# A change to a kernel

A Trainium2 kernel in raw Bass. Each change is traced through the code before it is run; then its result is given, and at the end why.

## The inputs

From the reference program:

~~~python
kernel_name = 'mk_lm_tower_d2_tok_ids1024_r4_63945b'
~~~

The reference program's inputs, by name, type and shape:

~~~text
x: int32 [16, 128]
L0_tok_domain_map: int32 [50257]
L0_tok_emb_table: float32 [50257, 256]
L0_tok_W_exp: float32 [8, 32, 256]
L0_tok_W_proj: float32 [8, 256, 32]
L0_attn_W_dq: float32 [128, 256]
L0_attn_W_uq: float32 [256, 128]
L0_attn_W_dkv: float32 [128, 256]
L0_attn_W_uk: float32 [256, 128]
L0_attn_W_uv: float32 [256, 128]
L0_attn_W_o: float32 [256, 256]
L0_ffn_gate_w: float32 [256, 8]
L0_ffn_gate_b: float32 [8]
L0_ffn_expert_w: float32 [8, 256, 256]
L0_ffn_expert_b: float32 [8, 256]
L1_attn_conv_w: float32 [256, 4]
L1_attn_in_w: float32 [64, 256]
L1_attn_in_b: float32 [64]
L1_attn_dt_w: float32 [16, 256]
L1_attn_dt_b: float32 [16]
L1_attn_tr_w: float32 [64, 16]
L1_attn_out_w: float32 [256, 64]
L1_attn_out_b: float32 [256]
L1_ffn_w_gate: float32 [704, 256]
L1_ffn_w_up: float32 [704, 256]
L1_ffn_w_down: float32 [256, 704]
~~~

## The kernel

This version passes the check below. Parts that the changes do not touch are left out, as marked.

~~~python
import concourse.bass as bass
from concourse import mybir
from contextlib import ExitStack
F32 = mybir.dt.float32
BF16 = mybir.dt.bfloat16
I32 = mybir.dt.int32
ALU = mybir.AluOpType
ACT = mybir.ActivationFunctionType
AX = mybir.AxisListType
SEQS = 16
T = 128
D = 256
KD = D // 128
DOMAINS = 8
EXPAND = 32
LATENT = 128
# ... lines 17 to 23 left out
STATE = 64
RANK = 16
TAPS = 4
# ... lines 27 to 32 left out
PAIRS = SEQS // 2
# ... lines 34 to 37 left out
GU_TILES = 2 * INNER // 128
WEIGHT_PIECES = 6
# ... lines 40 to 45 stand in the diff
def tower(nc, ids, domain_map, emb_table, w_expand, w_project, w_dq, w_uqT, w_dq_rows, w_dkv,
          w_uq, w_uk, w_uv, w_oT, gate_w, gate_b, expert_w, expert_b, conv_w, in_wT, in_b, dt_wT,
          dt_b, tr_wT, out_wT, out_b, w_gate, w_up, w_down, out):
    ctx = ExitStack()
    with ctx:
        def sb(name, shape, dt=F32):
            return ctx.enter_context(nc.sbuf_tensor(name, shape, dt))
        def sem(name):
            return ctx.enter_context(nc.semaphore(name))
        def sems(name, count):
            return [sem(f"{name}{k}") for k in range(count)]
# ... lines 57 to 72 left out
        keff_sb = sb("keff_sb", [LATENT, D])
# ... lines 74 to 78 left out
        gateb_sb = sb("gateb_sb", [1, EXPERTS])
        expw_sb = sb("expw_sb", [128, KD, EXPERTS, D])
# ... lines 81 to 87 stand in the diff
        outw_sb = sb("outw_sb", [STATE + 1, D])
        w_raw = sb("w_raw", [128, WEIGHT_PIECES, INNER])
# ... lines 90 to 109 left out
        latT = sb("latT", [LATENT, 2, 2, T])
# ... lines 111 to 126 left out
        wT = sb("wT", [EXPERTS, 2, T])
        acc = sb("acc", [T, 2, D])
# ... lines 129 to 134 stand in the diff
        rstd = sb("rstd", [T, 4, 2, 1])
        proj_all = sb("proj_all", [STATE, T, SEQS])
        drive = sb("drive", [STATE, T, SEQS])
        gated_all = probs[0:STATE, 1].rearrange("p h q -> p (h q)").rearrange("p (t s) -> p t s", s=SEQS)
        u_now = sb("u_now", [STATE, SEQS])
        stT = sb("stT", [STATE + 1, 2, T])
# ... lines 141 to 151 left out
        psum = ctx.enter_context(nc.psum_tensor("psum", [128, 8, 512], F32))
        pq = psum[:, 0:4, :]
        pback = [psum[:, 4 + u, :] for u in (0, 1)]
        pfront = [psum[:, 6 + u, :] for u in (0, 1)]
# ... lines 156 to 158 left out
        ids_loaded = sem("ids_loaded")
        a_weights, a_rest = sem("a_weights"), sem("a_rest")
        b_weights = sem("b_weights")
        gathered = sems("gathered", 3)
        stored = sems("stored", 2)
        turned = sems("turned", 3)
        pool_set = sem("pool_set")
        dve_set = sem("dve_set")
        route_step = sem("route_step")
        prep_pe = sem("prep_pe")
        prep_copied = sem("prep_copied")
        wt_pe = sem("wt_pe")
        wt_copied = sem("wt_copied")
        base_copied = sem("base_copied")
        baseT_done, xT_ready = sem("baseT_done"), sem("xT_ready")
        expand_done, masked = sem("expand_done"), sem("masked")
        maskT_done, eT_ready = sem("maskT_done"), sem("eT_ready")
        proj_done, h1_done = sem("proj_done"), sem("h1_done")
        ln_stats, ln_aggr = sems("ln_stats", 4), sems("ln_aggr", 4)
        ln_eps, ln_rstd, ln_norm = sems("ln_eps", 4), sems("ln_rstd", 4), sems("ln_norm", 4)
        xnT_done, nT_ready = sem("xnT_done"), sem("nT_ready")
        lat_done, lat_ready = sem("lat_done"), sem("lat_ready")
        q_done, q_ready = sem("q_done"), sem("q_ready")
        k_done, k_ready = sem("k_done"), sem("k_ready")
        v_done, v_ready = sem("v_done"), sem("v_ready")
        s_done, s_max, p_ready = sems("s_done", 4), sems("s_max", 4), sems("p_ready", 4)
        pt_done, pt_ready = sems("pt_done", 4), sems("pt_ready", 4)
        yT_ready, yT_back = sem("yT_ready"), sem("yT_back")
        y_done, y_rsum, y_scaled, h2_done = sem("y_done"), sem("y_rsum"), sem("y_scaled"), sem("h2_done")
        xn2T_done, n2T_ready = sem("xn2T_done"), sem("n2T_ready")
        gate_done, gate_max, gate_exp = sem("gate_done"), sem("gate_max"), sem("gate_exp")
        gate_step = sems("gate_step", 5)
        w_ready = sem("w_ready")
        wT_done, wT_ready, bias_done = sem("wT_done"), sem("wT_ready"), sem("bias_done")
        moe_done, moe_read = sems("moe_done", 4), sems("moe_read", 4)
# ... lines 194 to 201 stand in the diff
        qx = sems("qx", 9)
        xqT_done, xqT_ready = sem("xqT_done"), sem("xqT_ready")
        gu_done, sil_gate, hm_ready = sem("gu_done"), sem("sil_gate"), sem("hm_ready")
        qh = sems("qh", 9)
        hqT_done, hqT_ready = sems("hqT_done", 2), sems("hqT_ready", 2)
        down_done, res_ready = sem("down_done"), sem("res_ready")
        block = ctx.enter_context(nc.Block())
        CONSTANTS = 5 + DOMAINS
        def wait(eng, s, value):
            if isinstance(value, int) and value <= 0:
                return
            eng.wait_ge(s, value)
        def wait_apart(eng, s, value):
            if not isinstance(value, int):
                eng.wait_ge(s, 1)
            eng.wait_ge(s, value)
        def counts(eng, i):
            if isinstance(i, int):
                return 2 * i, [2 * i + 1, 2 * i + 2]
            return eng.snap(2 * i), [eng.snap(2 * i + 1), eng.snap(2 * i + 2)]
        def count(eng, i, u, ahead=0):
            return 2 * i + u + ahead + 1 if isinstance(i, int) else eng.snap(2 * i + (u + ahead + 1))
        AHEAD = 40
        def steps_beside(j):
# ... lines 226 to 241 stand in the diff
            (wdq_sb[:], w_dq.rearrange("(k p) n -> p k n", p=128)),
            (wdkv_sb[:], w_dkv.rearrange("(k p) n -> p k n", p=128)),
# ... lines 244 to 249 left out
            (gatew_sb[:], gate_w.rearrange("(k p) n -> p k n", p=128)),
            (gateb_sb[:], gate_b),
# ... lines 252 to 258 stand in the diff
            (outw_sb[0:STATE, :], out_wT),
            (outw_sb[STATE:, :], out_b),
# ... lines 261 to 290 left out
        def _(pool):
# ... lines 292 to 314 left out
            def rstd_of(k, u, n):
                pool.wait_ge(ln_aggr[k], n)
                pool.tensor_tensor(rstd[:, k, u, :], meanvar[:, k, u, 1:2], ln_eps_col[:],
                                   ALU.add).then_inc(ln_eps[k], 1)
# ... lines 319 to 325 stand in the diff
                if front:
                    if isinstance(i, int):
                        pool.wait_ge(gathered[i + 1], 64)
                    for u in (0, 1):
                        wait(pool, baseT_done, fbefore)
# ... lines 331 to 336 stand in the diff
                    rstd_of(0, 0, fn[0])
                    rstd_of(0, 1, fn[1])
                if first:
                    gather(3)
                if back:
                    rstd_of(1, 0, n[0])
                if first:
                    gather(4)
                if back:
                    rstd_of(1, 1, n[1])
                    if first:
                        gather(5)
# ... lines 349 to 354 stand in the diff
                    pool.wait_ge(gathered[2], 64 * (PAIRS - 2))
            over_pairs(pool, body)
            def states(j):
                pool.wait_ge(silu_done, STEPS * (j + 1))
                wait(pool, outp_done, j - 1)
                g, p = (x[:, STEPS * j:STEPS * (j + 1), :].rearrange("p t s -> p (t s)") for x in (gated_all, proj_all))
                pool.tensor_tensor(stT[0:STATE, j % 2, :], g, p, ALU.add).then_inc(st_ready, 1)
            def rescale(values, scales, dst, given, n):
                v3, d3 = (x.rearrange("p (b e) -> p b e", e=BLOCK) for x in (values, dst))
                pool.tensor_tensor(d3, v3, scales.unsqueeze(2).to_broadcast(list(v3.shape)),
                                   ALU.mult).then_inc(given, 1)
# ... lines 366 to 396 left out
        def _(pe):
            mm = nc.tensor.matmul
# ... lines 399 to 403 left out
            for k in range(KD):
                last = mm(pback[0][:, 0:D], wuv_sb[:, k, :], woT_sb[:, k, :],
# ... lines 406 to 408 left out
            mm(pfront[1][:, 0:D], uk_prod[:], wdqr_sb[:], start=True, stop=True).then_inc(prep_pe, 1)
            pe.wait_ge(pool_set, CONSTANTS + 3)
            def transposes(bank, src, rows=T, chunks=KD):
                for k in range(chunks):
# ... lines 413 to 420 stand in the diff
                        if u == 0:
                            wait(pe, moe_read[g], before)
                        else:
                            pe.wait_ge(p_ready[g], n[0])
                    if 0 in quarters:
                        pe.wait_ge(q_ready, n[u])
                        pe.wait_ge(k_ready, n[u])
                    for j in range(HPQ):
                        for g in quarters:
                            mm(pq[:, g, j * T:(j + 1) * T], qT[g * GROUP:(g + 1) * GROUP, u, j // 2, :],
                               kT[g * GROUP:(g + 1) * GROUP, u, j % 2, j // 2, :], start=(j == 0),
                               stop=False, skip_group_check=True)
                    for g in quarters:
                        mm(pq[:, g, :], ident_bf[:], causal_bf[:].rearrange("p h q -> p (h q)"),
                           start=False, stop=True, skip_group_check=True).then_inc(s_done[g], 1)
# ... lines 436 to 445 left out
                def attend(u, g):
                    pe.wait_ge(pt_ready[g], n[u])
                    if g == 0:
                        pe.wait_ge(v_ready, n[u])
                        wait(pe, d_stored, before)
# ... lines 451 to 460 left out
                def gate_input(u):
# ... lines 462 to 464 left out
                    transposes(pback[u], n2_tok[:, u, :]).then_inc(xn2T_done, 1)
# ... lines 466 to 472 left out
                def experts(u, g):
# ... lines 474 to 479 left out
                    for k in range(KD):
                        last = mm(pq[:, g, :], n2T[:, u, k, :],
# ... lines 482 to 484 left out
                def gate_transposed(u):
                    pe.wait_ge(w_ready, n[u])
                    nc.tensor.transpose(pback[u][0:EXPERTS, 0:T], g_w[:, u, :], ident[:]).then_inc(wT_done, 1)
                def expert_bias(u):
                    pe.wait_ge(wT_ready, n[u])
                    mm(pback[u][:, 0:D], wT[:, u, :], expb_sb[:], start=True, stop=True).then_inc(bias_done, 1)
# ... lines 491 to 512 stand in the diff
                        last = mm(pfront[u][:, c * T:(c + 1) * T], w[:, c * 128:(c + 1) * 128], x,
                                  start=True, stop=True)
                    last.then_inc(done, 1)
                def values(u):
                    pe.wait_ge(k_ready, fn[u])
                    mm(pfront[u][:, 0:D], latT[:, u, 1, :], veff_sb[:], start=True, stop=True).then_inc(v_done, 1)
                def compress(u):
                    pe.wait_ge(nT_ready, fn[u])
                    for c, w in enumerate((wdq_sb, wdkv_sb)):
# ... lines 522 to 531 left out
                def masked_transposed(u):
                    pe.wait_ge(masked, fn[u])
                    transposes(pfront[u], e_tok[:, u, :]).then_inc(maskT_done, 1)
# ... lines 535 to 540 left out
                if front:
                    for u in (0, 1):
                        pe.wait_ge(base_copied, fn[u])
                        wait(pe, v_ready, later(pe, fbefore, u - 1))
                        transposes(pfront[u], x_tok[:, u, :]).then_inc(baseT_done, 1)
                if back:
                    scores(0, range(QUARTERS))
                def weights_transposed(job):
# ... lines 549 to 553 left out
                    bank = pfront[job % 2]
                    if job < GU_JOBS:
                        tiles = range(2 * job, min(2 * job + 2, GU_TILES))
                        for x, m in enumerate(tiles):
                            for k in range(KD):
                                at = (k * len(tiles) + x) * 128
                                last = nc.tensor.transpose(bank[:, at:at + 128],
                                                           wgu_raw[:, m, k * 128:(k + 1) * 128], ident[:])
                    else:
                        for x in (0, 1):
                            k = 2 * (job - GU_JOBS) + x
                            rows = min(128, INNER - 128 * k)
                            for m in range(KD):
                                at = x * D + m * 128
                                last = nc.tensor.transpose(bank[0:rows, at:at + 128],
                                                           wd_raw[:, m, k * 128:k * 128 + rows], ident[:])
# ... lines 570 to 575 stand in the diff
                    scores(1, (0, 1))
                if front:
                    expand(1)
                if not front:
# ... lines 580 to 585 stand in the diff
                    probs_transposed(0, 0)
                if front:
# ... lines 588 to 617 left out
                if front:
                    for u in (0, 1):
                        pe.wait_ge(ln_norm[0], fn[u])
                        transposes(pfront[u], n_tok[:, u, :]).then_inc(xnT_done, 1)
# ... lines 622 to 629 left out
                if back:
# ... lines 631 to 643 left out
                    experts(1, 2)
                    gate_transposed(1)
# ... lines 646 to 673 stand in the diff
            pe.wait_ge(moe_read[3], SEQS)
            pe.wait_ge(d_stored, SEQS)
            pe.wait_ge(wt_copied, WEIGHT_JOBS)
            def outp(j):
# ... lines 678 to 680 left out
                mm(poutp, stT[:, j % 2, :], outw_sb[:], start=True, stop=True).then_inc(outp_done, 1)
# ... lines 682 to 731 left out
        def _(act):
# ... lines 733 to 735 left out
            copy(uk_prod[:], pfront[0][:, 0:LATENT], prep_copied)
            act.wait_ge(prep_pe, 2)
            copy(veff_sb[:], pback[0][:, 0:D], prep_copied)
            def by_chunk(dst, src):
                copy(dst.rearrange("l (c g x) -> l c g x", c=KD, x=GROUP),
                     src.rearrange("l (g c x) -> l c g x", c=KD, x=GROUP), prep_copied)
            by_chunk(wuqT_sb, wuqT_raw)
# ... lines 743 to 750 stand in the diff
                    if g == 0:
                        wait(act, pt_done[3], before)
                    for j in range(HPQ):
                        h = HPQ * g + j
                        last = nc.scalar.activation(probs[:, u, h, :], pq[:, g, j * T:(j + 1) * T], ACT.Exp,
                                                    bias=neg_max[:, u, h:h + 1])
# ... lines 757 to 761 left out
                def gate_input(u):
                    act.wait_ge(xn2T_done, n[u])
                    copy(n2T[:, u].rearrange("p k t -> p (k t)"), pback[u][:, 0:D], n2T_ready)
                def gate(u):
                    act.wait_ge(gate_max, n[u])
                    nc.scalar.activation(g_exp[:, u, :], pback[u][:, 0:EXPERTS], ACT.Exp,
                                         bias=g_small[:, u, 0:1], accum_out=g_small[:, u, 1:2]).then_inc(gate_exp, 1)
                def gate_transposed(u):
                    act.wait_ge(wT_done, n[u])
                    copy(wT[:, u, :], pback[u][0:EXPERTS, 0:T], wT_ready)
# ... lines 772 to 781 stand in the diff
                def keys(u):
                    act.wait_ge(k_done, fn[u])
                    for r in (0, 1):
                        last = nc.scalar.activation(kT[:, u, r].rearrange("p g t -> p (g t)"), pfront[u][:, 0:D],
                                                    ACT.Identity, scale=of_parity[:, r:r + 1])
                    last.then_inc(k_ready, 1)
                def weights_transposed(job):
                    act.wait_ge(wt_pe, job + 1)
                    bank = pfront[job % 2]
# ... lines 791 to 793 left out
                    else:
                        k = 2 * (job - GU_JOBS)
                        if job < WEIGHT_JOBS - 1:
                            copy(wdT[:, k:k + 2, :], bank[:, :].rearrange("p (k n) -> p k n", k=2), wt_copied)
                        else:
                            rows = INNER - 128 * (KI - 1)
                            nc.scalar.activation(wdT[:, k, :], bank[:, 0:D], ACT.Copy)
                            copy(wdT[0:rows, k + 1, :], bank[0:rows, D:2 * D], wt_copied)
                if front:
                    for u in (0, 1):
                        act.wait_ge(baseT_done, fn[u])
# ... lines 805 to 810 stand in the diff
                    exps(1, 0)
                    exps(1, 1)
# ... lines 813 to 853 left out
                if back:
                    gate_input(0)
                    gate(0)
                    gate_transposed(0)
                    gate_input(1)
# ... lines 859 to 878 stand in the diff
                    act.wait_ge(d_stored, SEQS)
                wait(act, u_ready, t)
                nc.scalar.activation(gated_all[:, t, :], u_now[:], ACT.Silu).then_inc(silu_done, 1)
# ... lines 882 to 884 left out
            def sizes(values, dst, steps, n):
                act.wait_ge(steps[4], n)
                nc.scalar.activation(dst, values, ACT.Abs, scale=MAGIC).then_inc(steps[5], 1)
# ... lines 888 to 938 left out
        def _(dve):
            V = nc.vector
            def fp4(k, src, tmp, size, sc, steps, n):
# ... lines 942 to 946 left out
                if k > 0:
                    dve.wait_ge(steps[k - 1], n)
                if k == 0:
                    V.tensor_reduce(sc[:, 0, :], s3, AX.X, ALU.max, apply_absolute_value=True).then_inc(steps[0], 1)
                elif k == 1:
                    V.tensor_scalar(sc[:, 1, :], sc[:, 0, :], -1.0 / 6.0, -1e-12, ALU.mult,
                                    ALU.min).then_inc(steps[1], 1)
                elif k == 2:
                    V.tensor_scalar(sc[:, 0, :], sc[:, 1, :], -TIE_DOWN, None, ALU.mult).then_inc(steps[2], 1)
                elif k == 3:
                    V.reciprocal(sc[:, 2, :], sc[:, 0, :]).then_inc(steps[3], 1)
                elif k == 4:
                    V.tensor_tensor(t3, s3, per_block(2), ALU.mult).then_inc(steps[4], 1)
                elif k == 6:
                    V.scalar_tensor_tensor(out=tmp, in0=size, scalar=LEAST_SIZE, in1=tmp, op0=ALU.max,
                                           op1=ALU.add).then_inc(steps[6], 1)
                elif k == 7:
                    V.scalar_tensor_tensor(out=tmp, in0=size, scalar=LEAST_SIZE, in1=tmp, op0=ALU.max,
                                           op1=ALU.subtract).then_inc(steps[7], 1)
            V.memset(v_aug[:], 1.0).then_inc(dve_set, 1)
            V.memset(n3T[:], 0.0).then_inc(dve_set, 1)
            V.memset(stT[:], 1.0).then_inc(dve_set, 1)
            V.memset(ones_row[:], 1.0).then_inc(dve_set, 1)
            dve.wait_ge(pool_set, CONSTANTS + 1)
            V.tensor_reduce(head_rows[:], ident[:].rearrange("p (h d) -> p h d", d=HS), AX.X,
                            ALU.add).then_inc(dve_set, 1)
            dve.wait_ge(dve_set, 5)
            V.tensor_reduce(of_parity[:], head_rows[:].rearrange("p (g r) -> p r g", r=2), AX.X,
# ... lines 975 to 990 stand in the diff
                if part == 0:
# ... lines 992 to 994 left out
                V.tensor_tensor(routed[:, a:b, :], dom_f[:, a:b].unsqueeze(2).to_broadcast([T, b - a, DOMAINS]),
                                dom_no[:].unsqueeze(1).to_broadcast([T, b - a, DOMAINS]),
# ... lines 997 to 1007 left out
            def ln_apply(k, u, n, x, dst):
# ... lines 1009 to 1016 stand in the diff
                        dve.wait_ge(s_done[g], n[u])
# ... lines 1018 to 1024 left out
                def attention_out(u):
# ... lines 1026 to 1029 left out
                    V.tensor_tensor(y_tok[:, u, :].rearrange("p (h d) -> p h d", h=HEADS), yv[:, :, 0:HS],
                                    rsum[:, u, :].unsqueeze(2).to_broadcast([T, HEADS, HS]),
                                    ALU.mult).then_inc(y_scaled, 1)
                    dve.wait_ge(y_scaled, n[u])
                    V.tensor_tensor(seq(hidden, i, u), seq(hidden, i, u), y_tok[:, u, :], ALU.add).then_inc(h2_done, 1)
# ... lines 1035 to 1039 left out
                def gate_weights(u):
# ... lines 1041 to 1043 left out
                    V.tensor_scalar(g_prob[:, u, :], g_exp[:, u, :], g_small[:, u, 2:3], None,
                                    ALU.mult).then_inc(gate_step[1], 1)
# ... lines 1046 to 1050 left out
                    V.scalar_tensor_tensor(out=g_small[:, u, 4:5], in0=g_small[:, u, 3:4], scalar=0.0,
                                           in1=g_small[:, u, 3:4], op0=ALU.is_equal,
                                           op1=ALU.add).then_inc(gate_step[3], 1)
# ... lines 1054 to 1056 left out
                    V.tensor_scalar(g_w[:, u, :], g_kept[:, u, :], g_small[:, u, 5:6], None,
                                    ALU.mult).then_inc(w_ready, 1)
                def mix(u):
                    chains = (acc, acc2)
                    dve.wait_ge(w_ready, n[u])
                    for g in range(QUARTERS):
# ... lines 1063 to 1065 left out
                        for x in range(EPQ):
# ... lines 1067 to 1070 left out
                            else:
                                last = V.scalar_tensor_tensor(out=a[:, u, :], in0=p, scalar=g_w[:, u, e:e + 1],
                                                              in1=a[:, u, :], op0=ALU.mult, op1=ALU.add)
                        last.then_inc(moe_read[g], 1)
                    dve.wait_ge(moe_read[QUARTERS - 1], n[u])
                    V.tensor_tensor(acc[:, u, :], acc[:, u, :], acc2[:, u, :], ALU.add).then_inc(mix_step[0], 1)
                    dve.wait_ge(bias_done, n[u])
                    dve.wait_ge(mix_step[0], n[u])
                    V.tensor_tensor(acc[:, u, :], pback[u][:, 0:D], acc[:, u, :], ALU.add).then_inc(mix_step[1], 1)
# ... lines 1080 to 1100 stand in the diff
                                  pfront[u][:, 0:D].rearrange("p (h d) -> p h d", h=HEADS)).then_inc(v_ready, 1)
                def weights(k):
                    if isinstance(i, int):
                        return
                    raw = w_raw[:, bass.ds(i - 1, 1), :].rearrange("p c n -> p (c n)")
                    r3, t3 = (x.rearrange("p (b e) -> p b e", e=BLOCK) for x in (raw, w_tmp))
                    def per_block(c):
                        return w_sc[:, c, :].unsqueeze(2).to_broadcast([128, INNER // BLOCK, BLOCK])
                    if k == 0:
                        dve.wait_ge(b_weights, 16 * len(b_loads))
                    else:
                        dve.wait_ge(w_step, dve.snap(WEIGHT_STEPS * i + (k - WEIGHT_STEPS)))
                    if k == 0:
                        V.tensor_reduce(w_sc[:, 0, :], r3, AX.X, ALU.max,
                                        apply_absolute_value=True).then_inc(w_step, 1)
                    elif k == 1:
                        V.tensor_scalar(w_sc[:, 1, :], w_sc[:, 0, :], 1.0 / 6.0, 1e-12, ALU.mult,
                                        ALU.max).then_inc(w_step, 1)
                    elif k == 2:
                        V.tensor_scalar(w_sc[:, 0, :], w_sc[:, 1, :], TIE_DOWN, None, ALU.mult).then_inc(w_step, 1)
                    elif k == 3:
                        V.reciprocal(w_sc[:, 2, :], w_sc[:, 0, :]).then_inc(w_step, 1)
                    elif k == 4:
                        V.tensor_tensor(t3, r3, per_block(2), ALU.mult).then_inc(w_step, 1)
                    elif k == 5:
                        V.tensor_scalar(w_mag.bitcast(I32), w_tmp.bitcast(I32), EXPONENT_BITS, HALF_BIT,
                                        ALU.bitwise_and, ALU.bitwise_or).then_inc(w_step, 1)
                    elif k == 6:
                        V.tensor_scalar(w_mag, w_mag, 1.5, MAGIC, ALU.max, ALU.mult).then_inc(w_step, 1)
                    elif k == 7:
                        V.tensor_tensor(w_tmp, w_tmp, w_mag, ALU.add).then_inc(w_step, 1)
                    elif k == 8:
                        V.tensor_tensor(w_tmp, w_tmp, w_mag, ALU.subtract).then_inc(w_step, 1)
                    elif k == 9:
                        V.tensor_tensor(r3, t3, per_block(1), ALU.mult).then_inc(w_step, 1)
                if front and isinstance(i, int) and i < 1:
                    route(i + 1)
                def expanded(u):
                    dve.wait_ge(expand_done, fn[u])
                    V.tensor_tensor(e_tok[:, u, :].rearrange("p (n e) -> p n e", n=DOMAINS),
# ... lines 1141 to 1150 stand in the diff
                if front:
# ... lines 1152 to 1162 stand in the diff
                        V.scalar_tensor_tensor(out=seq(hidden, i + 1, u), in0=pfront[u][:, 0:D], scalar=0.1,
                                               in1=seq(hidden, i + 1, u), op0=ALU.mult, op1=ALU.add).then_inc(h1_done, 1)
                        ln_stat(0, u, fn[u], seq(hidden, i + 1, u), h1_done)
                    for u in (0, 1):
# ... lines 1167 to 1195 stand in the diff
                if isinstance(i, int) and i == 0:
                    route(2)
            over_pairs(dve, body)
            dve.wait_ge(d_stored, SEQS)
            def advance(t):
                if t + 1 < T:
                    dve.wait_ge(silu_done, t + 1)
                    V.tensor_tensor(u_now[:], gated_all[:, t, :], drive[:, t, :], ALU.add).then_inc(u_ready, 1)
            def add_outp(j):
# ... lines 1205 to 1207 left out
                V.tensor_tensor(by_time[:, j, :], poutp, by_time[:, j, :], ALU.add).then_inc(h4_done, 1)
# ... lines 1209 to 1220 left out
            def h_product(j):
# ... lines 1222 to 1224 left out
                V.tensor_tensor(hm[:, u, :], sil[:, u, :], pgu[u][:, INNER:2 * INNER],
                                ALU.mult).then_inc(hm_ready, 1)
# ... lines 1227 to 1231 left out
            def result(j):
                dve.wait_ge(down_done, j + 1)
                wait(dve, stored[j % 2], 16 * (j // 2))
                V.tensor_tensor(res[:, j % 2, :], pdown, by_time[:, j, :], ALU.add).then_inc(res_ready, 1)
# ... lines 1236 to 1378 left out
~~~

## The check

Each version is built for the chip and then run in the instruction-level simulator with its race detector on. The run must end, and the outputs must be finite and agree with the reference within bounds. A version can fail by a data race, a semaphore race, a deadlock, NaN or inf, wrong values, a read of memory that it has not written, or a refusal by the build. The simulator fills memory that was never written with NaN and refuses most reads of bytes that still belong to an earlier tile.

## Change 1, to the kernel above

~~~diff
--- before.py
+++ after.py
@@ -40,6 +40,7 @@
 WEIGHT_STEPS = 10
 GU_JOBS = (GU_TILES + 1) // 2
 WEIGHT_JOBS = GU_JOBS + KI // 2
+POOL_STEPS = 2 * TAPS - 1
 STEPS = 8
 TILES = T // STEPS
 TIE_DOWN = 1.0 + 2.0 ** -22
@@ -81,7 +82,7 @@
         expb_sb = sb("expb_sb", [EXPERTS, D])
         convw_sb = sb("convw_sb", [128, KD, TAPS])
         inw_sb = sb("inw_sb", [128, KD, STATE])
-        intap = sb("intap", [128, TAPS, KD, STATE + RANK])
+        dtw_sb = sb("dtw_sb", [128, KD, RANK])
         inb_sb = sb("inb_sb", [STATE, 1])
         dtb_sb = sb("dtb_sb", [STATE + RANK, 1])
         trw_sb = sb("trw_sb", [STATE + RANK, STATE])
@@ -129,6 +130,8 @@
         acc2 = sb("acc2", [T, 2, D])
         n3_tok = sb("n3_tok", [T, 2, D])
         n3T = sb("n3T", [128, 2, KD, TAPS - 1 + T])
+        mixed = sb("mixed", [128, KD, 2, T])
+        tap_prod = sb("tap_prod", [128, TAPS - 1, 2, T])
         dt_act = sb("dt_act", [STATE + RANK, 2, T])
         stats = sb("stats", [T, 4, 2, 6])
         meanvar = sb("meanvar", [T, 4, 2, 2])
@@ -194,8 +197,9 @@
         mix_step = sems("mix_step", 2)
         h3_done = sem("h3_done")
         xn3T_done, n3T_ready = sem("xn3T_done"), sem("n3T_ready")
+        conv_dve, conv_pool, conv_last = sem("conv_dve"), sem("conv_pool"), sems("conv_last", KD)
         in_done, p_stored, dt_ready = sem("in_done"), sem("p_stored"), sem("dt_ready")
-        delta_done, d_stored = sem("delta_done"), sem("d_stored")
+        rank_done, delta_done, d_stored = sem("rank_done"), sem("delta_done"), sem("d_stored")
         silu_done, u_ready = sem("silu_done"), sem("u_ready")
         w_step = sem("w_step")
         st_ready, outp_done, h4_done = sem("st_ready"), sem("outp_done"), sem("h4_done")
@@ -226,16 +230,20 @@
             return range(min(T, AHEAD + STEPS * j), min(T, AHEAD + STEPS * (j + 1)))
         def later(eng, n, by):
             return n + by if isinstance(n, int) else eng.snap(n + by)
+        def sequences(eng, i, n):
+            return 2 * i + n if isinstance(i, int) else eng.snap(2 * i + n)
+        def conv_steps(eng, i, each, m):
+            return each * i + m if isinstance(i, int) else eng.snap(each * i + m)
         def seq(tensor, i, u):
             if isinstance(i, int):
                 return tensor[:, 2 * i + u, :]
             return tensor[:, bass.ds(2 * i + u, 1), :].rearrange("p s d -> p (s d)")
         def over_pairs(eng, body):
-            body(-1, front=True, back=False)
-            body(0, front=True, back=True)
+            body(-1, front=True, back=False, rec=False)
+            body(0, front=True, back=True, rec=False)
             with eng.Fori(1, PAIRS - 1) as i:
-                body(i, front=True, back=True)
-            body(PAIRS - 1, front=False, back=True)
+                body(i, front=True, back=True, rec=True)
+            body(PAIRS - 1, front=False, back=True, rec=True)
         a_loads = [
             (wexp_sb[:], w_expand.rearrange("(k p) n -> p k n", p=128)),
             (wproj_sb[:], w_project.rearrange("(k p) n -> p k n", p=128)),
@@ -252,7 +260,7 @@
             (expb_sb[:], expert_b),
             (convw_sb[:], conv_w.rearrange("(k p) n -> p k n", p=128)),
             (inw_sb[:], in_wT.rearrange("(k p) n -> p k n", p=128)),
-            (intap[:, TAPS - 1, :, STATE:], dt_wT.rearrange("(k p) n -> p k n", p=128)),
+            (dtw_sb[:], dt_wT.rearrange("(k p) n -> p k n", p=128)),
             (inb_sb[:], in_b),
             (dtb_sb[STATE:, :], dt_b),
             (trw_sb[STATE:, :], tr_wT),
@@ -319,7 +327,19 @@
                 pool.wait_ge(ln_eps[k], n)
                 pool.tensor_tensor(rstd[:, k, u, :], rstd[:, k, u, :], minus_half[:],
                                    ALU.pow).then_inc(ln_rstd[k], 1)
-            def body(i, front, back):
+            def convolved(i, behind, u0, u1):
+                pool.wait_ge(n3T_ready, sequences(pool, i, u1 - 2 * behind))
+                if isinstance(i, int):
+                    pool.wait_ge(dve_set, 7)
+                k, y = KD - 1, mixed[:, KD - 1, u0:u1, :]
+                for j in range(TAPS):
+                    pool.tensor_tensor(y if j == TAPS - 1 else tap_prod[:, j, u0:u1, :], n3T[:, u0:u1, k, j:j + T],
+                                       convw_sb[:, k, j:j + 1].unsqueeze(2).to_broadcast([128, u1 - u0, T]),
+                                       ALU.mult).then_inc(conv_pool, 1)
+                for j in range(TAPS - 1):
+                    pool.wait_ge(conv_pool, conv_steps(pool, i, POOL_STEPS, TAPS + j - POOL_STEPS * behind))
+                    pool.tensor_tensor(y, y, tap_prod[:, j, u0:u1, :], ALU.add).then_inc(conv_pool, 1)
+            def body(i, front, back, rec):
                 before, n = counts(pool, i) if back else (None, None)
                 fbefore, fn = counts(pool, i + 1) if front else (None, None)
                 first = isinstance(i, int) and i == 0
@@ -331,6 +351,8 @@
                         pool.tensor_copy(x_tok[:, u, :], seq(hidden, i + 1, u)).then_inc(base_copied, 1)
                 if not back:
                     gather(1)
+                if rec:
+                    convolved(i, 1, 0, 2)
                 if first:
                     gather(2)
                 if front:
@@ -349,6 +371,8 @@
                     rstd_of(2, 0, n[0])
                     if first:
                         gather(6)
+                    if not front:
+                        convolved(i, 0, 0, 1)
                     rstd_of(2, 1, n[1])
                 if first:
                     gather(7)
@@ -413,8 +437,9 @@
                     last = nc.tensor.transpose(bank[:, k * 128:k * 128 + rows], src[:, k * 128:(k + 1) * 128],
                                                ident[:])
                 return last
-            def body(i, front, back):
+            def body(i, front, back, rec):
                 before, n = counts(pe, i) if back else (None, None)
+                last_pair = back and not front
                 fbefore, fn = counts(pe, i + 1) if front else (None, None)
                 def scores(u, quarters):
                     for g in quarters:
@@ -491,22 +516,37 @@
                 def recurrence_transposed(u):
                     pe.wait_ge(ln_norm[2], n[u])
                     transposes(pback[u], n3_tok[:, u, :]).then_inc(xn3T_done, 1)
-                def recurrence_inputs(u):
-                    if isinstance(i, int) and 2 * i + u == 0:
-                        pe.wait_ge(dve_set, 7)
-                    pe.wait_ge(n3T_ready, n[u])
-                    now = [(TAPS - 1, k) for k in range(KD)]
-                    steps = [now[0]] + [(j, k) for j in range(TAPS - 1) for k in range(KD)] + [now[1]]
-                    for x, (j, k) in enumerate(steps):
-                        m = STATE + RANK if j == TAPS - 1 else STATE
-                        last = mm(pback[u][0:m, 0:T], intap[:, j, k, 0:m], n3T[:, u, k, j:j + T],
-                                  start=(x == 0), stop=(x == len(steps) - 1), skip_group_check=True)
+                def of_rank(u):
+                    pe.wait_ge(n3T_ready, sequences(pe, i, u + 1))
+                    for k in range(KD):
+                        last = mm(pback[0][STATE:STATE + RANK, u * T:(u + 1) * T], dtw_sb[:, k, :],
+                                  n3T[:, u, k, TAPS - 1:], start=(k == 0), stop=(k == KD - 1), skip_group_check=True)
+                    last.then_inc(rank_done, 1)
+                def project_in(u, steps, counts):
+                    for k in range(KD):
+                        pe.wait_ge(steps[k], counts[k])
+                        last = mm(pback[0][0:STATE, u * T:(u + 1) * T], inw_sb[:, k, :], mixed[:, k, u, :],
+                                  start=(k == 0), stop=(k == KD - 1), skip_group_check=True)
                     last.then_inc(in_done, 1)
-                def delta(u):
-                    pe.wait_ge(dt_ready, n[u])
-                    pe.wait_ge(p_stored, n[u])
-                    mm(pback[u][0:STATE, 0:T], trw_sb[STATE:, :], dt_act[STATE:, u, :],
-                       start=True, stop=True).then_inc(delta_done, 1)
+                def recurrence_inputs():
+                    pe.wait_ge(n3T_ready, sequences(pe, i, 0))
+                    for k in range(KD):
+                        if k == 0:
+                            pe.wait_ge(conv_dve, conv_steps(pe, i, TAPS, 0))
+                        else:
+                            pe.wait_ge(conv_pool, conv_steps(pe, i, POOL_STEPS, 0))
+                        projected = mm(pback[0][0:STATE, 0:2 * T], inw_sb[:, k, :],
+                                       mixed[:, k, :, :].rearrange("p u t -> p (u t)"),
+                                       start=(k == 0), stop=(k == KD - 1), skip_group_check=True)
+                        ranks = mm(pback[0][STATE:STATE + RANK, 0:2 * T], dtw_sb[:, k, :],
+                                   n3T[:, :, k, TAPS - 1:], start=(k == 0), stop=(k == KD - 1), skip_group_check=True)
+                    projected.then_inc(in_done, 2)
+                    ranks.then_inc(rank_done, 2)
+                def delta(u0, u1, behind):
+                    pe.wait_ge(dt_ready, sequences(pe, i, u1 - 2 * behind))
+                    mm(pback[0][0:STATE, (2 + u0) * T:(2 + u1) * T], trw_sb[STATE:, :],
+                       dt_act[STATE:, u0:u1, :].rearrange("p u t -> p (u t)"),
+                       start=True, stop=True, skip_group_check=True).then_inc(delta_done, u1 - u0)
                 def heads(u, ready, w, x, done):
                     pe.wait_ge(ready, fn[u])
                     for c in range(KD):
@@ -570,6 +610,8 @@
                     last.then_inc(wt_pe, 1)
                 if front:
                     expand(0)
+                if rec:
+                    recurrence_inputs()
                 if not front:
                     weights_transposed(0)
                 if back:
@@ -580,6 +622,8 @@
                     weights_transposed(1)
                 if back:
                     scores(1, (2, 3))
+                    if rec:
+                        delta(0, 2, 1)
                     if not front:
                         weights_transposed(2)
                         weights_transposed(3)
@@ -646,28 +690,25 @@
                     recurrence_transposed(0)
                     experts(1, 3)
                     expert_bias(1)
+                if last_pair:
+                    of_rank(0)
+                    project_in(0, (conv_dve, conv_pool), (TAPS * PAIRS, POOL_STEPS * PAIRS))
+                    delta(0, 1, 0)
                 if front:
                     compress(1)
-                if back:
-                    recurrence_inputs(0)
-                if front:
                     heads(0, lat_ready, wuqT_sb, latT[:, 0, 0, :], q_done)
                     heads(1, lat_ready, wuqT_sb, latT[:, 1, 0, :], q_done)
                     heads(0, q_ready, keff_sb, latT[:, 0, 1, :], k_done)
+                    heads(1, q_ready, keff_sb, latT[:, 1, 1, :], k_done)
+                    values(0)
                 if back:
                     recurrence_transposed(1)
                 if front:
-                    heads(1, q_ready, keff_sb, latT[:, 1, 1, :], k_done)
-                if back:
-                    recurrence_inputs(1)
-                if front:
-                    values(0)
-                if back:
-                    delta(0)
-                if front:
                     values(1)
-                if back:
-                    delta(1)
+                if last_pair:
+                    of_rank(1)
+                    project_in(1, conv_last, (TAPS, TAPS))
+                    delta(1, 2, 0)
             pe.wait_ge(prep_copied, 4)
             pe.wait_ge(dve_set, 4)
             over_pairs(pe, body)
@@ -743,8 +784,9 @@
             act.wait_ge(prep_pe, 3)
             by_chunk(keff_sb[:], pfront[1][:, 0:D])
             act.wait_ge(dve_set, 6)
-            def body(i, front, back):
+            def body(i, front, back, rec):
                 before, n = counts(act, i) if back else (None, None)
+                last_pair = back and not front
                 fbefore, fn = counts(act, i + 1) if front else (None, None)
                 def exps(u, g):
                     act.wait_ge(s_max[g], n[u])
@@ -772,10 +814,11 @@
                 def recurrence_transposed(u):
                     act.wait_ge(xn3T_done, n[u])
                     copy(n3T[:, u, :, TAPS - 1:], pback[u][:, 0:D].rearrange("p (k t) -> p k t", k=KD), n3T_ready)
-                def recurrence_inputs(u):
-                    act.wait_ge(in_done, n[u])
-                    nc.scalar.activation(dt_act[STATE:, u, :], pback[u][STATE:STATE + RANK, 0:T], ACT.Tanh,
-                                         bias=dtb_sb[STATE:, :]).then_inc(dt_ready, 1)
+                def rank_inputs(u0, u1, behind):
+                    act.wait_ge(rank_done, sequences(act, i, u1 - 2 * behind))
+                    nc.scalar.activation(dt_act[STATE:, u0:u1, :].rearrange("p u t -> p (u t)"),
+                                         pback[0][STATE:STATE + RANK, u0 * T:u1 * T], ACT.Tanh,
+                                         bias=dtb_sb[STATE:, :]).then_inc(dt_ready, u1 - u0)
                 def queries(u):
                     act.wait_ge(q_done, fn[u])
                     copy(qT[:, u].rearrange("p g t -> p (g t)"), pfront[u][:, 0:D], q_ready, scale=HS ** -0.5)
@@ -805,6 +848,8 @@
                         copy(xT[:, u].rearrange("p k t -> p (k t)"), pfront[u][:, 0:D], xT_ready)
                 if back:
                     for g in range(QUARTERS):
+                        if g == 3 and rec:
+                            rank_inputs(0, 2, 1)
                         exps(0, g)
                     if not front:
                         weights_transposed(0)
@@ -859,20 +904,18 @@
                     gate(1)
                     gate_transposed(1)
                     recurrence_transposed(0)
+                if last_pair:
+                    rank_inputs(0, 1, 0)
                 if front:
                     compressed(1)
-                if back:
-                    recurrence_inputs(0)
-                if front:
                     queries(0)
                     queries(1)
                     keys(0)
+                    keys(1)
                 if back:
                     recurrence_transposed(1)
-                if front:
-                    keys(1)
-                if back:
-                    recurrence_inputs(1)
+                if last_pair:
+                    rank_inputs(1, 2, 0)
             over_pairs(act, body)
             def gated(t):
                 if t == 0:
@@ -975,16 +1018,8 @@
                             ALU.add).then_inc(dve_set, 1)
             def taps():
                 dve.wait_ge(a_rest, 16 * (len(a_loads) - ATTENTION_LOADS))
-                for j in range(TAPS):
-                    for k in range(KD):
-                        if j == TAPS - 1:
-                            last = V.scalar_tensor_tensor(out=intap[:, j, k, 0:STATE], in0=inw_sb[:, k, :],
-                                                          scalar=convw_sb[:, k, j:j + 1], in1=inw_sb[:, k, :],
-                                                          op0=ALU.mult, op1=ALU.add)
-                        else:
-                            last = V.tensor_scalar(intap[:, j, k, 0:STATE], inw_sb[:, k, :],
-                                                   convw_sb[:, k, j:j + 1], None, ALU.mult)
-                last.then_inc(dve_set, 1)
+                V.tensor_scalar(convw_sb[:, :, TAPS - 1], convw_sb[:, :, TAPS - 1], 1.0, None,
+                                ALU.add).then_inc(dve_set, 1)
             def route(part):
                 a, b = ((0, 2), (2, 4), (4, SEQS))[part]
                 dve.wait_ge(gathered[part], 32 * (b - a))
@@ -1009,8 +1044,9 @@
                 dve.wait_ge(ln_rstd[k], n)
                 V.tensor_scalar(dst, x, meanvar[:, k, u, 0:1], rstd[:, k, u, :], ALU.subtract,
                                 ALU.mult).then_inc(ln_norm[k], 1)
-            def body(i, front, back):
+            def body(i, front, back, rec):
                 before, n = counts(dve, i) if back else (None, None)
+                last_pair = back and not front
                 fbefore, fn = counts(dve, i + 1) if front else (None, None)
                 def maxima(u, quarters):
                     for g in quarters:
@@ -1080,21 +1116,36 @@
                     dve.wait_ge(mix_step[1], n[u])
                     V.tensor_tensor(seq(hidden, i, u), seq(hidden, i, u), acc[:, u, :], ALU.add).then_inc(h3_done, 1)
                     ln_stat(2, u, n[u], seq(hidden, i, u), h3_done)
-                def step_major(tensor, u, steps=T):
-                    if isinstance(i, int):
-                        return tensor[:, 0:steps, 2 * i + u]
-                    return tensor[:, 0:steps, bass.ds(2 * i + u, 1)].rearrange("p t s -> p (t s)")
-                def projected(u):
-                    dve.wait_ge(in_done, n[u])
-                    V.tensor_scalar(step_major(proj_all, u), pback[u][0:STATE, 0:T], inb_sb[:], None,
-                                    ALU.add).then_inc(p_stored, 1)
-                def deltas(u):
-                    dve.wait_ge(delta_done, n[u])
-                    dve.wait_ge(p_stored, n[u])
-                    V.tensor_scalar(u_now[:, 2 * i + u:2 * i + u + 1] if isinstance(i, int) else u_now[:, bass.ds(2 * i + u, 1)],
-                                    pback[u][0:STATE, 0:1], 1.0, None, ALU.mult)
-                    V.tensor_tensor(step_major(drive, u, T - 1), pback[u][0:STATE, 1:T], step_major(proj_all, u, T - 1),
-                                    ALU.add).then_inc(d_stored, 1)
+                def step_major(tensor, u0, u1, behind, steps=T):
+                    at = 2 * i + (u0 - 2 * behind)
+                    own = slice(at, at + u1 - u0) if isinstance(i, int) else bass.ds(at, u1 - u0)
+                    return tensor[:, 0:steps, own].rearrange("p t s -> p s t")
+                def of_bank(u0, u1):
+                    return pback[0][0:STATE, u0 * T:u1 * T].rearrange("p (s t) -> p s t", t=T)
+                def projected(u0, u1, behind):
+                    dve.wait_ge(in_done, sequences(dve, i, u1 - 2 * behind))
+                    V.tensor_scalar(step_major(proj_all, u0, u1, behind), of_bank(u0, u1), inb_sb[:], None,
+                                    ALU.add).then_inc(p_stored, u1 - u0)
+                def deltas(u0, u1, behind):
+                    dve.wait_ge(delta_done, sequences(dve, i, u1 - 2 * behind))
+                    dve.wait_ge(p_stored, sequences(dve, i, u1 - 2 * behind))
+                    at = 2 * i + (u0 - 2 * behind)
+                    first = of_bank(2 + u0, 2 + u1)[:, :, 0]
+                    V.tensor_scalar(u_now[:, at:at + u1 - u0] if isinstance(i, int) else u_now[:, bass.ds(at, u1 - u0)],
+                                    first, 1.0, None, ALU.mult)
+                    V.tensor_tensor(step_major(drive, u0, u1, behind, T - 1), of_bank(2 + u0, 2 + u1)[:, :, 1:],
+                                    step_major(proj_all, u0, u1, behind, T - 1), ALU.add).then_inc(d_stored, u1 - u0)
+                def convolved(k, u0, u1, behind, steps, at):
+                    dve.wait_ge(n3T_ready, sequences(dve, i, u1 - 2 * behind))
+                    y = mixed[:, k, u0:u1, :]
+                    for j in (TAPS - 1, *range(TAPS - 1)):
+                        x = n3T[:, u0:u1, k, j:j + T]
+                        if j == TAPS - 1:
+                            V.tensor_scalar(y, x, convw_sb[:, k, j:j + 1], None, ALU.mult).then_inc(steps, 1)
+                        else:
+                            dve.wait_ge(steps, at + j + 1 if isinstance(at, int) else dve.snap(at + (j + 1)))
+                            V.scalar_tensor_tensor(out=y, in0=x, scalar=convw_sb[:, k, j:j + 1], in1=y,
+                                                   op0=ALU.mult, op1=ALU.add).then_inc(steps, 1)
                 def values(u):
                     dve.wait_ge(v_done, fn[u])
                     V.tensor_copy(v_aug[:, u, :, 0:HS],
@@ -1141,10 +1192,14 @@
                                     pfront[u][:, 0:D].rearrange("p (n e) -> p n e", n=DOMAINS),
                                     seq(routed, i + 1, u).unsqueeze(2).to_broadcast([T, DOMAINS, EXPAND]),
                                     ALU.mult).then_inc(masked, 1)
+                if rec:
+                    convolved(0, 0, 2, 1, conv_dve, TAPS * i - TAPS)
                 if back:
                     maxima(0, range(QUARTERS))
                 if front:
                     expanded(0)
+                if rec:
+                    projected(0, 2, 1)
                 if back:
                     weights(0)
                     maxima(1, (0, 1))
@@ -1152,11 +1207,14 @@
                     expanded(1)
                 if back:
                     maxima(1, (2, 3))
+                    if rec:
+                        deltas(0, 2, 1)
                     for g in range(3):
                         probs_out(0, g)
                     weights(1)
                     weights(2)
                     weights(3)
+                    weights(4)
                 if front:
                     for u in (0, 1):
                         dve.wait_ge(proj_done, fn[u])
@@ -1167,29 +1225,34 @@
                         ln_apply(0, u, fn[u], seq(hidden, i + 1, u), n_tok[:, u, :])
                 if back:
                     attention_out(0)
+                    weights(5)
                     ln_apply(1, 0, n[0], seq(hidden, i, 0), n2_tok[:, 0, :])
+                    weights(6)
+                    weights(7)
                     gate(0)
                     gate_weights(0)
                     attention_out(1)
+                    weights(8)
                     ln_apply(1, 1, n[1], seq(hidden, i, 1), n2_tok[:, 1, :])
                     mix(0)
                     gate(1)
                     gate_weights(1)
                     ln_apply(2, 0, n[0], seq(hidden, i, 0), n3_tok[:, 0, :])
                     mix(1)
-                    projected(0)
+                    if last_pair:
+                        convolved(0, 0, 1, 0, conv_dve, TAPS * i)
                     ln_apply(2, 1, n[1], seq(hidden, i, 1), n3_tok[:, 1, :])
-                    for k in range(4, 9):
-                        weights(k)
-                    projected(1)
+                    if last_pair:
+                        projected(0, 1, 0)
+                        deltas(0, 1, 0)
+                        convolved(0, 1, 2, 0, conv_last[0], 0)
+                        convolved(1, 1, 2, 0, conv_last[1], 0)
+                        projected(1, 2, 0)
+                        deltas(1, 2, 0)
                 if front:
                     values(0)
-                if back:
-                    deltas(0)
-                if front:
                     values(1)
                 if back:
-                    deltas(1)
                     weights(9)
                 if not back:
                     taps()
~~~

### Trace

1. The diff, hunk by hunk.
- Constants: `POOL_STEPS = 2 * TAPS - 1` = 7.
- SBUF: `intap` is replaced by `dtw_sb` [128,2,16]. `mixed` [128,2,2,128] and `tap_prod` [128,3,2,128] are added.
- Semaphores: `conv_dve`, `conv_pool`, `conv_last` (2) and `rank_done` are added.
- Helpers: `sequences`, `conv_steps`, and a `rec` flag, true for i = 1..7.
- Load: `dt_wT` now goes to `dtw_sb`.
- Pool: `convolved` for chunk k = 1.
- PE: `recurrence_inputs` and `delta` work on whole pairs, one pair late, all in `pback[0]`. The last pair uses `of_rank`, `project_in` and `delta`. The heads are reordered.
- ACT: `rank_inputs` goes before `exps(0, 3)`, and `keys(1)` moves.
- DVE: `taps` becomes an add of 1. `convolved` is added, `projected` and `deltas` work on pairs, and `weights(4..8)` move earlier.

2. Counts in the loop. At i = 1, `sequences(i, 0)` is 2, which is pair 0 in `n3T_ready`. DVE starts at `TAPS * i - TAPS` = 0 and increments four times; its waits are 1, 2, 3. PE waits for 4. Pool's waits are 7 - 7 + 4 + j = 4, 5, 6, and PE waits for 7. At i = 4 PE waits for 16 and 28. At i = 7 the late pair gives 28 and 49. The last pair then raises them to 32 and 56, matching `TAPS * PAIRS` and `POOL_STEPS * PAIRS`. `conv_last[k]` ends at 4 = `TAPS`. `in_done` rises by 2 for each of seven pairs, then to 15 and 16. These counts close.

3. Arithmetic and shapes. Before, the current tap was in·conv + in. Now `convw_sb[:, :, TAPS - 1]` has 1 added, so `mixed` holds n3 plus the convolution, and `inw_sb` multiplies it once. `step_major` gives [64, 2, 128], as does `of_bank`. `first` is [64, 2] and `u_now` takes two columns. Values agree.

4. Is the adjusted `convw_sb` visible to Pool at i = 1, where no `dve_set` wait is emitted? Pool waits for `n3T_ready` 2. That needs ACT's copy, PE's transpose and DVE's `ln_norm[2]` of pair 0, which is behind `taps()` on the strict FIFO of DVE. `taps()` itself waits for `a_rest`, which covers `dtw_sb` and `inw_sb`. It closes through that chain.

5. Can ACT overwrite `n3T` while the late convolution reads it? The new copy needs `xn3T_done`, which needs a DVE `ln_norm[2]` placed after `projected(0, 2, 1)`. That waits for `in_done`, which PE gives only after `conv_dve` and `conv_pool`. PE's own rank reads precede its transpose in PE order. The same chain protects `mixed` and `tap_prod` from the next pair's writes. Closed.

6. Is `pback[0]` reused too early? In the loop `recurrence_inputs` waits for `n3T_ready` 2i, after ACT's last read of that bank. Later `attend` has `wait(pe, d_stored, before)` with `before` = 2i, exactly what the late `deltas` reaches. `delta` waits for `dt_ready`, so ACT's rank read is over. Bytes are protected on these paths.

7. Do accumulation bits clash? Projection uses partitions 0:64, rank uses 64:80. The Trainium skill's PSUM page clears bits per bank and 32-partition quadrant, so the two open groups are independent. `delta` starts after the projection group has stopped, and it clears bits, not data.

8. Deadlock in the tail? Pool's `convolved(i, 0, 0, 1)` waits for `n3T_ready` 15 before `rstd_of(2, 1, n[1])`. PE's `recurrence_transposed(0)` and ACT's copy do not need that rstd. DVE convolves before `ln_apply(2, 1)`. PE gets 32 and 56, then `dt_ready` 15, since `of_rank(0)` comes first. No cycle. In the loop, rank input before `exps(0, 3)` needs only `scores(0)`, `expand(0)` and the two convolutions, all issued without that exp.

9. Reordered heads: `heads(1, q_ready, keff_sb, ...)` waits for the query copy out of `pfront[1]`, and `values(u)` waits for `k_ready`. Both close. The moved `weights` steps keep their `w_step` order. The definitions of `w_tmp` and `w_mag` are left out, so any alias is undecided. The SBUF growth is 128 + 2048 + 3072 - 2560 = 2688 bytes per partition, and the total cannot be formed.

10. The old `delta` had `pe.wait_ge(p_stored, n[u])`; the new one has only `pe.wait_ge(dt_ready, ...)`. Is the projection read finished when `delta` writes? DVE's `projected` reads `pback[0][0:STATE, u0 * T:u1 * T]`. `delta` writes `pback[0][0:STATE, (2 + u0) * T:(2 + u1) * T]`. The bytes differ, but both are bank 4, quadrants 0 and 1. The PSUM page says a PE write and a DVE read of one bank and quadrant collide even at disjoint columns, and asks for a guard by bank and quadrant.

11. Does another chain order them? In the loop PE passes `scores(1, ...)`, which needs `p_ready` of sequence 0. That needs `maxima(0)`, which stands before `projected` on DVE. `dt_ready` comes from ACT and `rank_done`. None of these needs `p_stored`. The loop gives time between the two, but no printed order.

12. The last sequence. DVE ends `convolved(1, 1, 2, 0, conv_last[1], 0)` and goes to `projected(1, 2, 0)`, waiting for `in_done` 16. PE runs the final `project_in(1)` matmul, which increments `in_done`, and `delta(1, 2, 0)` is next. `of_rank(1)` was issued before the convolution waits, so `dt_ready` 16 is likely there already. PE writes columns 384:512 of bank 4 while DVE reads columns 128:256 of it on partitions 0:64. DVE's wait for `delta_done` comes only in `deltas`, after the read. Nothing orders the pair, and the timing makes overlap likely.

13. Operands: `then_inc(..., 2)` on compute instructions departs from the Trainium skill's "compute semaphores by 1". Whether the build refuses it is not shown. The unflattened `n3T[:, :, k, TAPS - 1:]` has 256 free elements for an output of 256.

14. Weighing. Counts, bytes and values close. The one fault found is the lost `p_stored` order between DVE's read and PE's `delta` write in bank 4, met first at i = 1 as missing order and most sharply in the last sequence. A check of bytes alone would let it through. A check by bank would report it. The forecast is a PSUM bank conflict, with real doubt about how strictly the detector treats disjoint columns.

Verdict before the run: it fails with a data race (chance of passing: 44 in 100).

### Result

The version failed with a data race.

~~~text
PsumBankConflict: PSUM bank conflict (core 0): PE WRITE(psum) and the earlier DVE READ(psum) both use PSUM bank 4, partitions 0-31, and nothing orders them: the earlier instruction is DVE instruction #112 and engine PE is only synchronized with DVE instructions through #110.
Prior Instruction I-3113 : DVE TensorScalarPtr out=[dt.float32@proj_all_set:R[DVE_tmp_3111][[2048, 64], [1, 2], [16, 128]]] in=[dt.float32@psum_set+2048:[[4096, 64], [1, 256]], dt.float32@inb_sb_set:[[1, 64], [1, 1]]] op0=AluOpType.add reverse0=False op1=AluOpType.bypass reverse1=False apply_transpose=False is_tensor_scalar_addr=False is_scalar_tensor_tensor=False is_tensor_tensor_scan=False negate_second_output=False  update:S[p_stored]+=2
Current Instruction I-1047 :  PE Matmult out=[dt.float32@psum_set+2304:[[4096, 64], [1, 256]]] in=[dt.float32@dt_act_set+16384:[[256, 16], [1, 256]], dt.float32@trw_sb_set+4096:[[64, 16], [1, 64]]] start_tensor_calc=True stop_tensor_calc=True tile_size=(32, 64) tile_position=(64, 0)  update:S[delta_done]+=2
~~~

## Trying a fix

Steps 10 to 12 found it: I-3113, `projected` with `p_stored`+=2, reads from psum+2048, and I-1047, `delta`, writes from psum+2304, both in bank 4. PE is synchronized through DVE #110, not #112. `delta` must wait for `p_stored`; there, one wait covers every call.

~~~diff
--- before.py
+++ after.py
@@ -545,4 +545,5 @@
                 def delta(u0, u1, behind):
                     pe.wait_ge(dt_ready, sequences(pe, i, u1 - 2 * behind))
+                    pe.wait_ge(p_stored, sequences(pe, i, u1 - 2 * behind))
                     mm(pback[0][0:STATE, (2 + u0) * T:(2 + u1) * T], trw_sb[STATE:, :],
                        dt_act[STATE:, u0:u1, :].rearrange("p u t -> p (u t)"),
~~~

The counts are `2 * i` in the loop and 15 and 16 in the tail, exactly what `projected` reaches. Its `in_done` comes from PE before each `delta`, so no cycle appears. The tail's `project_in(1, ...)` follows `deltas(0, 1, 0)` through `conv_last`, and rank tiles lie in another quadrant. A hidden second fault, through left-out aliases such as `w_tmp` or the SBUF total, remains the main risk; a pass is likely. Chance of passing: 86 in 100.

The patched version passed the check.

The run confirms that the `p_stored` wait in `delta` orders the reported pair and closes no cycle; the patched version was not run on a chip. The patch cures the fault. It gives up the overlap of the `delta` matmul, and of PE work queued behind it, with the `projected` read. The same wait serves the two calls of the last pair, though no run tested those alone.

## Why change 1 failed

The deciding rule is in the message and in the Trainium skill's PSUM page: accesses of two engines to one bank and quadrant must be ordered, even at disjoint columns. Before the change, `pe.wait_ge(p_stored, n[u])` in `delta` gave that order. On a chip an overlap in time raises `PSUM_COLLISION` and mostly spoils the read. How often it would occur is not run.

The trace in hindsight. The forecast was right, by steps 10 and 11.

Step 6 holds for the paths it names, but it does not treat the last pair. There `of_rank(1)` waits for `n3T_ready` 16, which ACT gives after its `rank_inputs(0, 1, 0)` has read quadrant 2. `project_in(1, ...)` waits for `conv_last[0]`, which DVE raises after `projected(0, 1, 0)` and `deltas(0, 1, 0)`, so its write is ordered behind those reads too.

Step 14's doubt about disjoint columns is settled: the check reported them.

Step 13's doubt is settled: `update:S[p_stored]+=2` was built. Step 9 left the aliases and the SBUF total open; the patched version was built and passed with both unchanged. Step 12's timing was a guess, not run, and the message names the paired form, not the last sequence.

To carry over. When a change packs separate results into one PSUM bank or drops a wait, check every two engines that touch that bank and quadrant for an ordering chain, even where their columns are disjoint.
